# First hand-synchronised version of a fused masked-attention, residual and layer-norm kernel: slot plan, shared auxiliary PSUM banks and semaphore counts over five engines

A Trainium2 kernel in raw Bass, reviewed for correctness before it was run.

## The reference

~~~python
import numpy as np
import jax
import jax.numpy as jnp
def _softmax(x, axis=-1):
    return jax.nn.softmax(x, axis=axis)
def _gelu(x):
    return jax.nn.gelu(x, approximate=True)
def _silu(x):
    return jax.nn.silu(x)
def _sigmoid(x):
    return jax.nn.sigmoid(x)
def _layernorm(x, axis=-1, eps=1e-05):
    m = jnp.mean(x, axis=axis, keepdims=True)
    v = jnp.var(x, axis=axis, keepdims=True)
    return (x - m) / jnp.sqrt(v + eps)
def _scatter_add(tgt, idx, src, axis=0):
    return tgt.at[idx].add(src)
def _segment_sum(src, seg, n):
    return jax.ops.segment_sum(src, seg, n)
kernel_name = 'mk_adj_resnorm_d1_adj_r2_4d28b4'
def setup_inputs(seed: int=0):
    np.random.seed(seed)
    _w = jnp.asarray
    def _rec_inputs():
        import jax
        import jax.numpy as jnp
        _gk = jax.random.key(seed)
        x = -0.0002928 + 1 * jax.random.normal(jax.random.fold_in(_gk, 1), (8, 1024, 256), jnp.float32)
        _a = jax.random.bernoulli(jax.random.fold_in(_gk, 2), 0.0078125, (8, 1024, 1024))
        adj = _a
        return (x, adj)
    x, adj = _rec_inputs()
    def _L0_gnn_setup():
        import jax, jax.numpy as jnp
        import numpy as np
        QUERY_DIM = 256
        HEADS = 4
        DIM_HEAD = 64
        INNER = HEADS * DIM_HEAD
        B, N = (4, 1024)
        key = jax.random.key(seed)
        ks = jax.random.split(key, 6)
        s = 1.0 / np.sqrt(QUERY_DIM)
        x = jax.random.normal(ks[0], (B, N, QUERY_DIM), dtype=jnp.float32)
        adjacency_mask = jax.random.randint(ks[1], (B, N, N), 0, 2) > 0
        Wq = jax.random.normal(ks[2], (QUERY_DIM, INNER), dtype=jnp.float32) * s
        Wk = jax.random.normal(ks[3], (QUERY_DIM, INNER), dtype=jnp.float32) * s
        Wv = jax.random.normal(ks[4], (QUERY_DIM, INNER), dtype=jnp.float32) * s
        Wo = jax.random.normal(ks[5], (INNER, QUERY_DIM), dtype=jnp.float32) * (1.0 / np.sqrt(INNER))
        bo = jnp.zeros((QUERY_DIM,), dtype=jnp.float32)
        return {'x': x, 'adjacency_mask': adjacency_mask, 'Wq': Wq, 'Wk': Wk, 'Wv': Wv, 'Wo': Wo, 'bo': bo}
    _L0_gnn_all = _L0_gnn_setup()
    _L0_gnn_in = {k: v for k, v in _L0_gnn_all.items() if k in ('Wq', 'Wk', 'Wv', 'Wo', 'bo')}
    del _L0_gnn_all
    return {'x': x, 'adj': adj, 'L0_gnn_Wq': _L0_gnn_in['Wq'], 'L0_gnn_Wk': _L0_gnn_in['Wk'], 'L0_gnn_Wv': _L0_gnn_in['Wv'], 'L0_gnn_Wo': _L0_gnn_in['Wo'], 'L0_gnn_bo': _L0_gnn_in['bo']}
def reference(x, adj, L0_gnn_Wq, L0_gnn_Wk, L0_gnn_Wv, L0_gnn_Wo, L0_gnn_bo):
    import jax
    import jax.numpy as jnp
    def _L0_gnn_ref(x, adjacency_mask, Wq, Wk, Wv, Wo, bo):
        import jax, jax.numpy as jnp
        import numpy as np
        QUERY_DIM = 256
        HEADS = 4
        DIM_HEAD = 64
        INNER = HEADS * DIM_HEAD
        B, N = (4, 1024)
        scale = DIM_HEAD ** (-0.5)
        def split_heads(t):
            b, n, _ = t.shape
            return t.reshape(b, n, HEADS, DIM_HEAD).transpose(0, 2, 1, 3)
        q = split_heads(x @ Wq)
        k = split_heads(x @ Wk)
        v = split_heads(x @ Wv)
        sim = jnp.einsum('bhid,bhjd->bhij', q, k) * scale
        neg = -jnp.finfo(sim.dtype).max
        sim = jnp.where(adjacency_mask[:, None, :, :], sim, neg)
        attn = jax.nn.softmax(sim, axis=-1)
        out = jnp.einsum('bhij,bhjd->bhid', attn, v)
        out = out.transpose(0, 2, 1, 3).reshape(x.shape[0], x.shape[1], INNER)
        return out @ Wo + bo
    x = _layernorm(x + _L0_gnn_ref(x, adj, L0_gnn_Wq, L0_gnn_Wk, L0_gnn_Wv, L0_gnn_Wo, L0_gnn_bo), axis=-1)
    return x
_drawn_inputs = setup_inputs
def setup_inputs(seed=0):
    import zlib
    import numpy as np
    out = dict(_drawn_inputs(seed))
    spreads = {'L0_gnn_bo': (0.0, 0.1)}
    factors = {}
    for name, (base, spread) in spreads.items():
        noise = np.random.default_rng([zlib.crc32(name.encode()), seed]).standard_normal(out[name].shape)
        drawn = base * np.exp(spread * noise) if base else spread * noise
        out[name] = jnp.asarray(drawn.astype(out[name].dtype))
    for name, factor in factors.items():
        out[name] = (out[name] * factor).astype(out[name].dtype)
    return out
~~~

## The kernel

A first version; none has passed the check yet.

The kernel computes masked four-head attention, output projection, bias, residual and layer norm for eight batches, two heads per step. Scores use float32r matmuls on hi/lo-split queries and keys, and the row maximum enters as an extra contraction row. A static plan spreads the next step's maxima, the projections of the step after it, and the previous step's normalisation, over eight key-tile slots. PE, DVE and ACT walk the same plan, so side work shares two alternating PSUM banks, and each wait value is a formula of step and item index.

~~~python
from contextlib import ExitStack
import concourse.bass as bass
from concourse import mybir
F32 = mybir.dt.float32
F32R = mybir.dt.float32r
BF16 = mybir.dt.bfloat16
U8 = mybir.dt.uint8
ALU = mybir.AluOpType
ACT = mybir.ActivationFunctionType
AX_X = mybir.AxisListType.X
P = 128
HALF = 512
BIG = 2.0 ** 100
EPS = 1e-5
def slot_plan(pp):
    maxima = {1: [0], 2: [1], 3: [2], 4: [3, 4], 5: [5], 6: [6, 7]}
    plan = []
    for s in range(8):
        items = [("max", (i, h, f)) for i in maxima.get(s, []) for h in range(2) for f in range(2)]
        more = []
        if s == 3:
            more += [("l", 0), ("l", 1)]
        if s == 7:
            more += [("mt", 0), ("mt", 1)]
        more += [("prj", k) for k in {4: [0], 5: [1, 2], 6: [3]}.get(s, [])]
        if pp == 1:
            more += [("v", c) for c in {3: [0], 5: [1], 7: [2]}.get(s, [])]
        else:
            more += [("v", c) for c in {1: [3]}.get(s, [])]
            more += [("o", c) for c in {5: [0], 6: [1], 7: [2, 3]}.get(s, [])]
        if s == 7:
            items, more = more, []
        cuts = [[], [], [], []]
        for n, x in enumerate(items):
            cuts[n * 4 // max(len(items), 4)].append(x)
        for n, x in enumerate(more):
            cuts[3 - n % 4].append(x)
        plan.append(cuts)
    return plan
PLANS = [slot_plan(0), slot_plan(1)]
class AuxBanks:
    def __init__(self, banks):
        self.banks, self.n, self.reader = banks, 0, [None, None]
    def take(self, engine, reader):
        k = self.n % 2
        self.n += 1
        if self.reader[k] is not None:
            engine.wait_ge(*self.reader[k])
        self.reader[k] = reader
        return self.banks[k]
def masked_attention_residual_norm(nc, xt, x, adj, adjt, wq, wk, wv, wo, bo, out):
    B, N, D = x.shape
    H = 4
    DH = D // H
    PAIRS = H // 2
    T = N // P
    KT = D // P
    SCALE = DH ** -0.5
    RING = 4
    assert T == 8 and KT == 2 and DH == 64 and PAIRS == 2 and N == 2 * HALF
    xt_v = xt.rearrange("b (k p) n -> b p k n", p=P)
    x_v = x.rearrange("b (t p) d -> b p t d", p=P)
    out_v = out.rearrange("b (t p) d -> b p t d", p=P)
    adj_v = adj.rearrange("b (c t p) n -> b c p t n", p=P, t=2)
    adjt_v = adjt.rearrange("b (c t p) n -> b c p t n", p=P, t=2)
    w_v = [w.rearrange("(k p) n -> p k n", p=P) for w in (wq, wk, wv, wo)]
    with ExitStack() as ctx:
        def sb(name, shape, dt=F32):
            return ctx.enter_context(nc.sbuf_tensor(name, shape, dt))
        def psum(name, shape):
            return ctx.enter_context(nc.psum_tensor(name, shape, F32))
        def sem(name):
            return ctx.enter_context(nc.semaphore(name))
        w_sb = [sb(f"w{n}", [P, KT, D]) for n in ("q", "k", "v", "o")]
        bias_row = sb("bias_row", [P, D])
        ident = sb("ident", [P, P])
        ident0 = sb("ident0", [P, P])
        ones = sb("ones", [P, DH])
        eps = sb("eps", [P, 1])
        xt_sb = sb("xt_sb", [P, KT, N])
        adj_u8 = [sb(f"adj_u8_{i}", [P, 2, N], U8) for i in range(2)]
        mask_n = sb("mask_n", [P, T, N], BF16)
        mask_t = sb("mask_t", [P, T, N], BF16)
        q1 = [sb(f"q1_{i}", [P, 2, N], F32R) for i in range(2)]
        k1 = [sb(f"k1_{i}", [P, 2, N], F32R) for i in range(2)]
        q2 = [sb(f"q2_{i}", [P, 2, N], F32R) for i in range(2)]
        k2 = [sb(f"k2_{i}", [P, 2, N], F32R) for i in range(2)]
        hi = [sb("q_hi", [P, N], F32R), sb("k_hi", [P, N], F32R)]
        lo = [sb("q_lo", [P, N], F32R), sb("k_lo", [P, N], F32R)]
        v_sb = sb("v_sb", [P, T, D])
        probs = [sb(f"probs{i}", [P, 2, N]) for i in range(RING)]
        psums = sb("psums", [P, 2, N])
        ot = sb("ot", [P, PAIRS, N])
        rsum = sb("rsum", [P, N])
        y = sb("y", [P, T, D])
        mx = sb("mx", [P, T, 2, 2])
        m = sb("m", [P, T, 2])
        stats = sb("stats", [P, T, 6])
        mv = sb("mv", [P, T, 2])
        std = sb("std", [P, T])
        rstd = sb("rstd", [P, T])
        st = [psum(f"st{h}", [P, 2, HALF]) for h in range(2)]
        ot_ps = psum("ot_ps", [P, 2, HALF])
        aux = [psum(f"aux{i}", [P, HALF]) for i in range(2)]
        names = ("w_in bias_in xt_in adj_in0 adj_in1 x_in out_st op_in w_pool ident_set const_set sel_set "
                 "st_full pv_done max_full mt_full prj_full v_full l_full o_full "
                 "masked max_red m_done lo_done r_done n_done y_sum y_stat y_aggr y_rstd y_done "
                 "p_ready hi_done mrow_done v_ready ot_raw conv std_done sum_done xb_done")
        S = {n: sem(n) for n in names.split()}
        adj_in = [S["adj_in0"], S["adj_in1"]]
        def n_unit(s, j, h):
            return s * 16 + (2 * j + h + 1)
        def n_tile(s, j):
            return s * T + (j + 1)
        def n_max(s, i, h, f):
            return s * 32 + (4 * i + 2 * h + f + 1)
        def n_half(s, f):
            return s * 2 + (f + 1)
        def n_row(s, f):
            return s * 4 + (2 * f + 2)
        def n_prj(s, k):
            return s * 4 + (k + 1)
        def n_four(b, c):
            return b * 4 + (c + 1)
        def n_conv(b, c, transposed):
            return b * 8 + (4 * transposed + c + 1)
        def reader_of(kind, idx, b, pp):
            s = b * 2 + pp
            if kind == "max":
                return S["max_red"], n_max(s + 1, *idx)
            if kind == "mt":
                return S["mrow_done"], n_row(s + 1, idx)
            if kind == "prj":
                return S["lo_done"], n_prj(s + 2, idx)
            if kind == "v":
                return S["v_ready"], n_four(b + 1 if pp else b, idx)
            if kind == "l":
                return S["r_done"], n_half(s - 1, idx)
            return S["y_sum"], n_four(b - 1, idx)
        def present(kind, idx, b, pp, first, last):
            if kind in ("max", "mt"):
                return not (last and pp == 1)
            if kind == "prj":
                return not last
            if kind == "v":
                return not (last and pp == 1)
            if kind == "l":
                return not (first and pp == 0)
            return not first
        def drive(engine, body):
            body(0, True, False)
            with engine.Fori(1, B - 1) as b:
                body(b, False, False)
            body(B - 1, False, True)
        block = ctx.enter_context(nc.Block())
        @block.sync
        def _(sp):
            def load_adj(b, c, transposed):
                g = 4 * transposed + c
                if not (isinstance(b, int) and b == 0 and g < 2):
                    sp.wait_ge(S["conv"], b * 8 + (g - 1))
                src = (adjt_v if transposed else adj_v)[b, c]
                sp.dma_start(adj_u8[g % 2][:], src).then_inc(adj_in[g % 2], 16)
            def load_ops(s, par):
                sp.wait_ge(S["hi_done"], n_prj(s, 3))
                sp.wait_ge(S["lo_done"], n_prj(s, 3))
                if not isinstance(s, int) or s >= 2:
                    sp.wait_ge(S["st_full"], n_unit(s - 2, T - 1, 1))
                lohalf, hihalf = slice(0, DH), slice(DH, P)
                for src, dst in (
                    (hi[0][lohalf, :], q1[par][lohalf, 0]), (lo[0][lohalf, :], q1[par][hihalf, 0]),
                    (hi[1][lohalf, :], k1[par][lohalf, 0]), (hi[1][lohalf, :], k1[par][hihalf, 0]),
                    (lo[0][hihalf, :], q1[par][lohalf, 1]), (hi[0][hihalf, :], q1[par][hihalf, 1]),
                    (hi[1][hihalf, :], k1[par][lohalf, 1]), (hi[1][hihalf, :], k1[par][hihalf, 1]),
                    (hi[0][lohalf, :], q2[par][lohalf, 0]), (lo[1][lohalf, :], k2[par][lohalf, 0]),
                    (hi[0][hihalf, :], q2[par][hihalf, 1]), (lo[1][hihalf, :], k2[par][hihalf, 1]),
                ):
                    sp.dma_start(dst.bitcast(F32), src.bitcast(F32)).then_inc(S["op_in"], 16)
            def store(b):
                for f in range(2):
                    sp.wait_ge(S["y_done"], b * T + (T // 2) * (f + 1))
                    h = slice(f * T // 2, (f + 1) * T // 2)
                    sp.dma_start(out_v[b][:, h], y[:, h]).then_inc(S["out_st"], 16)
            def body(b, first, last):
                if not first:
                    pass
                if not last:
                    sp.wait_ge(S["v_full"], n_four(b, 3))
                    sp.dma_start(xt_sb[:], xt_v[b + 1]).then_inc(S["xt_in"], 16)
                    for c in range(4):
                        load_adj(b + 1, c, False)
                load_ops_next = not last
                if load_ops_next:
                    load_ops(b * 2 + 2, 0)
                if not first:
                    store(b - 1)
                    sp.wait_ge(S["out_st"], b * 32)
                sp.dma_start(y[:], x_v[b]).then_inc(S["x_in"], 16)
                if not last:
                    for c in range(4):
                        load_adj(b + 1, c, True)
                    load_ops(b * 2 + 3, 1)
            sp.dma_start(xt_sb[:], xt_v[0]).then_inc(S["xt_in"], 16)
            for n in range(4):
                sp.dma_start(w_sb[n][:], w_v[n]).then_inc(S["w_in"], 16)
            sp.dma_start(bias_row[:], bo.rearrange("(a d) -> a d", a=1).to_broadcast([P, D])).then_inc(S["bias_in"], 16)
            for c in range(4):
                load_adj(0, c, False)
            load_ops(0, 0)
            for c in range(4):
                load_adj(0, c, True)
            load_ops(1, 1)
            drive(nc.sync, body)
            store(B - 1)
            sp.wait_ge(S["out_st"], B * 32)
        @block.tensor
        def _(pe):
            banks = AuxBanks(aux)
            def scores(s, pp, j, h):
                if h == 0 and j == 0:
                    pe.wait_ge(S["mrow_done"], n_row(s, 1))
                if not (isinstance(s, int) and s == 0 and j == 0):
                    pe.wait_ge(S["p_ready"], s * 16 + (2 * j + h - 1))
                js = slice(j * P, (j + 1) * P)
                for f in range(2):
                    fs = slice(f * HALF, (f + 1) * HALF)
                    nc.tensor.matmul(st[h][:, f], k1[pp][:, h, js], q1[pp][:, h, fs], start=True, stop=False)
                for f in range(2):
                    fs = slice(f * HALF, (f + 1) * HALF)
                    last = nc.tensor.matmul(st[h][:, f], k2[pp][:, h, js], q2[pp][:, h, fs], start=False, stop=True)
                last.then_inc(S["st_full"], 1)
            def attend(s, pp, j, f):
                if f == 0:
                    pe.wait_ge(S["p_ready"], n_unit(s, j, 1))
                    if j % 2 == 0 and pp == 0:
                        pe.wait_ge(S["v_ready"], s * 2 + (j // 2 + 1))
                    if j == 0 and not (isinstance(s, int) and s == 0):
                        pe.wait_ge(S["ot_raw"], n_half(s - 1, 1))
                fs = slice(f * HALF, (f + 1) * HALF)
                for h in range(2):
                    c = (pp * 2 + h) * DH
                    last = nc.tensor.matmul(ot_ps[h * DH:(h + 1) * DH, f], v_sb[:, j, c:c + DH],
                                            probs[j % RING][:, h, fs], start=(j == 0), stop=(j == T - 1))
                if f == 1:
                    last.then_inc(S["pv_done"], 1)
            def item(kind, idx, b, pp):
                s = b * 2 + pp
                bank = banks.take(pe, reader_of(kind, idx, b, pp))
                if kind == "max":
                    i, h, f = idx
                    par = (pp + 1) % 2
                    if i == 0 and h == 0 and f == 0:
                        pe.wait_ge(S["op_in"], s * 192 + 384)
                    nc.tensor.matmul(bank[:], q1[par][:, h, i * P:(i + 1) * P], k1[par][:, h, f * HALF:(f + 1) * HALF],
                                     start=True, stop=True).then_inc(S["max_full"], 1)
                elif kind == "mt":
                    if idx == 0:
                        pe.wait_ge(S["m_done"], s + 2)
                    for t in range(4):
                        last = nc.tensor.transpose(bank[0:2, t * P:(t + 1) * P], m[:, 4 * idx + t, :], ident[:])
                    last.then_inc(S["mt_full"], 1)
                elif kind == "prj":
                    which, f = idx // 2, idx % 2
                    par = pp
                    if idx == 0 and par == 0:
                        pe.wait_ge(S["xt_in"], b * 16 + 32)
                    for k in range(KT):
                        last = nc.tensor.matmul(bank[:], w_sb[which][:, k, par * P:(par + 1) * P],
                                                xt_sb[:, k, f * HALF:(f + 1) * HALF], start=(k == 0), stop=(k == KT - 1))
                    last.then_inc(S["prj_full"], 1)
                elif kind == "v":
                    for t in range(2):
                        j = 2 * idx + t
                        for k in range(KT):
                            last = nc.tensor.matmul(bank[:, t * D:(t + 1) * D], xt_sb[:, k, j * P:(j + 1) * P],
                                                    w_sb[2][:, k, :], start=(k == 0), stop=(k == KT - 1))
                    last.then_inc(S["v_full"], 1)
                elif kind == "l":
                    if idx == 0:
                        pe.wait_ge(S["sum_done"], (s - 1) * (T - 1) + (T - 1))
                    for h in range(2):
                        last = nc.tensor.matmul(bank[h * DH:(h + 1) * DH, :], ones[:], psums[:, h, idx * HALF:(idx + 1) * HALF],
                                                start=True, stop=True)
                    last.then_inc(S["l_full"], 1)
                else:
                    if idx == 0:
                        pe.wait_ge(S["n_done"], n_half(b * 2 - 1, 1))
                    for t in range(2):
                        i = 2 * idx + t
                        for k in range(KT):
                            last = nc.tensor.matmul(bank[:, t * D:(t + 1) * D], ot[:, k, i * P:(i + 1) * P],
                                                    w_sb[3][:, k, :], start=(k == 0), stop=(k == KT - 1))
                    last.then_inc(S["o_full"], 1)
            def body(b, first, last):
                for pp in range(2):
                    s = b * 2 + pp
                    for j in range(T):
                        groups = PLANS[pp][j]
                        for g in range(4):
                            if g < 2:
                                scores(s, pp, j, g)
                            elif j > 0:
                                attend(s, pp, j - 1, g - 2)
                            elif not (first and pp == 0):
                                attend(s - 1, 1 - pp, T - 1, g - 2)
                            for kind, idx in groups[g]:
                                if present(kind, idx, b, pp, first, last):
                                    item(kind, idx, b, pp)
            pe.wait_ge(S["w_in"], 64)
            pe.wait_ge(S["xt_in"], 16)
            pe.wait_ge(S["const_set"], 2)
            for k in range(4):
                item("prj", k, -1, 0)
            for c in range(3):
                item("v", c, -1, 1)
            for k in range(4):
                item("prj", k, -1, 1)
            for i in range(T):
                for h in range(2):
                    for f in range(2):
                        item("max", (i, h, f), -1, 1)
            for f in range(2):
                item("mt", f, -1, 1)
            pe.wait_ge(S["sel_set"], 8)
            drive(nc.tensor, body)
            attend(2 * B - 1, 1, T - 1, 0)
            attend(2 * B - 1, 1, T - 1, 1)
            for f in range(2):
                item("l", f, B, 0)
            for c in range(4):
                item("o", c, B, 0)
        @block.vector
        def _(dve):
            banks = AuxBanks(aux)
            banks.reader = [None, None]
            def bank_of():
                k = banks.n % 2
                banks.n += 1
                return aux[k]
            def mask(s, j, h):
                if h == 0 and j % 2 == 0:
                    pass
                dve.wait_ge(S["st_full"], n_unit(s, j, h))
                nc.vector.tensor_tensor(out=st[h][:], in0=st[h][:],
                                        in1=mask_t[:, j, :].rearrange("p (a n) -> p a n", a=2),
                                        op=ALU.add).then_inc(S["masked"], 1)
            def norm(b, c):
                for t in range(2 * c, 2 * c + 2):
                    nc.vector.bn_stats(stats[:, t, :], y[:, t, :]).then_inc(S["y_stat"], 1)
            def finish(b):
                for t in range(T):
                    dve.wait_ge(S["y_stat"], b * T + (t + 1))
                    nc.vector.bn_aggr(mv[:, t, :], stats[:, t, :]).then_inc(S["y_aggr"], 1)
                dve.wait_ge(S["std_done"], b + 1)
                nc.vector.reciprocal(rstd[:], std[:]).then_inc(S["y_rstd"], 1)
                dve.wait_ge(S["y_rstd"], b + 1)
                for t in range(T):
                    nc.vector.tensor_scalar(y[:, t, :], y[:, t, :], mv[:, t, 0:1], rstd[:, t:t + 1],
                                            ALU.subtract, ALU.mult).then_inc(S["y_done"], 1)
            def item(kind, idx, b, pp):
                s = b * 2 + pp
                bank = bank_of()
                if kind == "max":
                    i, h, f = idx
                    if h == 0 and f == 0 and i % 2 == 0:
                        dve.wait_ge(S["conv"], n_conv(b + pp, i // 2, False))
                    dve.wait_ge(S["max_full"], n_max(s + 1, i, h, f))
                    if i == 0 and h == 0 and f == 0 and not (isinstance(s, int) and s < 0):
                        dve.wait_ge(S["m_done"], s + 1)
                    nc.vector.tensor_tensor_reduce(
                        out=bank[:], in0=bank[:], in1=mask_n[:, i, f * HALF:(f + 1) * HALF], scale=1.0,
                        scalar=-3.0e38, op0=ALU.add, op1=ALU.max, accum_out=mx[:, i, h, f:f + 1]).then_inc(S["max_red"], 1)
                    if i == T - 1 and h == 1 and f == 1:
                        dve.wait_ge(S["max_red"], n_max(s + 1, i, h, f))
                        if not (isinstance(s, int) and s < 0):
                            dve.wait_ge(S["mt_full"], n_half(s, 1))
                        nc.vector.tensor_reduce(m[:], mx[:], AX_X, ALU.max).then_inc(S["m_done"], 1)
                elif kind == "prj":
                    which, f = idx // 2, idx % 2
                    fs = slice(f * HALF, (f + 1) * HALF)
                    if idx == 0 and not (isinstance(s, int) and s < -1):
                        dve.wait_ge(S["op_in"], s * 192 + 384)
                    dve.wait_ge(S["hi_done"], n_prj(s + 2, idx))
                    nc.vector.tensor_tensor(out=lo[which][:, fs], in0=bank[:], in1=hi[which][:, fs].bitcast(F32),
                                            op=ALU.subtract).then_inc(S["lo_done"], 1)
                elif kind == "l":
                    fs = slice(idx * HALF, (idx + 1) * HALF)
                    dve.wait_ge(S["l_full"], n_half(s - 1, idx))
                    if not (isinstance(s, int) and s - 1 == 0):
                        dve.wait_ge(S["n_done"], n_half(s - 2, idx))
                    nc.vector.reciprocal(rsum[:, fs], bank[:]).then_inc(S["r_done"], 1)
                    dve.wait_ge(S["r_done"], n_half(s - 1, idx))
                    dve.wait_ge(S["ot_raw"], n_half(s - 1, idx))
                    nc.vector.tensor_tensor(out=ot[:, 1 - pp, fs], in0=ot[:, 1 - pp, fs], in1=rsum[:, fs],
                                            op=ALU.mult).then_inc(S["n_done"], 1)
                elif kind == "o":
                    if idx == 0:
                        dve.wait_ge(S["xb_done"], b)
                    dve.wait_ge(S["o_full"], n_four(b - 1, idx))
                    ys = y[:, 2 * idx:2 * idx + 2, :]
                    nc.vector.tensor_tensor(out=ys, in0=bank[:].rearrange("p (t d) -> p t d", t=2), in1=ys,
                                            op=ALU.add).then_inc(S["y_sum"], 1)
                    dve.wait_ge(S["y_sum"], n_four(b - 1, idx))
                    norm(b - 1, idx)
                    if idx == 3:
                        finish(b - 1)
            def body(b, first, last):
                for pp in range(2):
                    s = b * 2 + pp
                    for j in range(T):
                        for g in range(4):
                            if g < 2:
                                if g == 0 and pp == 0 and j % 2 == 0:
                                    dve.wait_ge(S["conv"], n_conv(b, j // 2, True))
                                mask(s, j, g)
                            for kind, idx in PLANS[pp][j][g]:
                                if present(kind, idx, b, pp, first, last):
                                    item(kind, idx, b, pp)
            dve.wait_ge(S["ident_set"], 1)
            for par in range(2):
                nc.vector.memset(q2[par][DH:P, 0, :].bitcast(F32), 0.0).then_inc(S["sel_set"], 1)
                nc.vector.memset(q2[par][0:DH, 1, :].bitcast(F32), 0.0).then_inc(S["sel_set"], 1)
                nc.vector.tensor_copy(k2[par][DH:P, 0, :], ident[DH:P, DH:DH + 1].to_broadcast([DH, N])).then_inc(S["sel_set"], 1)
                nc.vector.tensor_copy(k2[par][0:DH, 1, :], ident[0:DH, 1:2].to_broadcast([DH, N])).then_inc(S["sel_set"], 1)
            for k in range(4):
                item("prj", k, -1, 0)
            for c in range(3):
                item("v", c, -1, 1)
            for k in range(4):
                item("prj", k, -1, 1)
            for i in range(T):
                for h in range(2):
                    for f in range(2):
                        item("max", (i, h, f), -1, 1)
            for f in range(2):
                item("mt", f, -1, 1)
            drive(nc.vector, body)
            for f in range(2):
                item("l", f, B, 0)
            for c in range(4):
                item("o", c, B, 0)
        @block.scalar
        def _(act):
            banks = AuxBanks(aux)
            def bank_of():
                k = banks.n % 2
                banks.n += 1
                return aux[k]
            def convert(b, c, transposed):
                g = 4 * transposed + c
                act.wait_ge(adj_in[g % 2], b * 64 + 16 * (g // 2 + 1))
                if not (isinstance(b, int) and b == 0):
                    if transposed:
                        act.wait_ge(S["masked"], n_unit(b * 2 - 1, 2 * c + 1, 1))
                    else:
                        act.wait_ge(S["max_red"], n_max(b * 2 - 1, 2 * c + 1, 1, 1))
                dst = (mask_t if transposed else mask_n)[:, 2 * c:2 * c + 2, :]
                nc.scalar.activation(dst, adj_u8[g % 2][:], ACT.Copy, bias=-BIG, scale=BIG).then_inc(S["conv"], 1)
            def exp(s, pp, j, h):
                if h == 0 and not (isinstance(s, int) and s == 0 and j < RING):
                    act.wait_ge(S["pv_done"], s * T + (j - RING + 1))
                    if j < RING:
                        act.wait_ge(S["sum_done"], s * (T - 1) + min(j - RING + T, T - 1) - (T - 1))
                    else:
                        act.wait_ge(S["sum_done"], s * (T - 1) + max(j - RING, 1))
                act.wait_ge(S["masked"], n_unit(s, j, h))
                nc.scalar.activation(probs[j % RING][:, h, :].rearrange("p (a n) -> p a n", a=2), st[h][:],
                                     ACT.Exp, scale=SCALE).then_inc(S["p_ready"], 1)
            def item(kind, idx, b, pp):
                s = b * 2 + pp
                bank = bank_of()
                if kind == "mt":
                    act.wait_ge(S["mt_full"], n_half(s + 1, idx))
                    if idx == 0 and isinstance(s, int) and s < 0:
                        act.wait_ge(S["sel_set"], 8)
                    par = (pp + 1) % 2
                    fs = slice(idx * HALF, (idx + 1) * HALF)
                    nc.scalar.mul(q2[par][DH:DH + 2, 0, fs], bank[0:2, :], -1.0).then_inc(S["mrow_done"], 1)
                    nc.scalar.mul(q2[par][0:2, 1, fs], bank[0:2, :], -1.0).then_inc(S["mrow_done"], 1)
                elif kind == "prj":
                    which, f = idx // 2, idx % 2
                    if idx == 0 and not (isinstance(s, int) and s < -1):
                        act.wait_ge(S["op_in"], s * 192 + 384)
                    act.wait_ge(S["prj_full"], n_prj(s + 2, idx))
                    nc.scalar.copy(hi[which][:, f * HALF:(f + 1) * HALF], bank[:]).then_inc(S["hi_done"], 1)
                elif kind == "v":
                    bb = b + 1 if pp else b
                    act.wait_ge(S["v_full"], n_four(bb, idx))
                    if not (isinstance(bb, int) and bb == 0):
                        act.wait_ge(S["pv_done"], n_tile(bb * 2 - 1, 2 * idx + 1))
                    nc.scalar.copy(v_sb[:, 2 * idx:2 * idx + 2, :], bank[:].rearrange("p (t d) -> p t d", t=2)).then_inc(S["v_ready"], 1)
            def deviation(b):
                act.wait_ge(S["y_aggr"], b * T + T)
                nc.scalar.activation(std[:], mv[:, :, 1], ACT.Sqrt, bias=eps[:, 0:1], scale=1.0).then_inc(S["std_done"], 1)
            def body(b, first, last):
                for pp in range(2):
                    s = b * 2 + pp
                    for j in range(T):
                        for g in range(4):
                            if g < 2:
                                exp(s, pp, j, g)
                            if g == 3 and j == 0 and not (first and pp == 0):
                                raw_step(b, pp, first)
                            for kind, idx in PLANS[pp][j][g]:
                                if present(kind, idx, b, pp, first, last):
                                    item(kind, idx, b, pp)
                        if not last:
                            if pp == 0 and j >= 4:
                                convert(b + 1, j - 4, False)
                            if pp == 1 and j % 2 == 1:
                                convert(b + 1, j // 2, True)
                        if pp == 0 and j == 7 and not first:
                            deviation(b - 1)
            def raw_step(b, pp, first):
                s = b * 2 + pp - 1
                q = 1 - pp
                act.wait_ge(S["pv_done"], n_tile(s, T - 1))
                if q == 0 and not first:
                    act.wait_ge(S["o_full"], b * 4)
                for f in range(2):
                    nc.scalar.copy(ot[:, q, f * HALF:(f + 1) * HALF], ot_ps[:, f]).then_inc(S["ot_raw"], 1)
            act.wait_ge(S["const_set"], 2)
            convert(0, 0, False)
            convert(0, 1, False)
            for k in range(4):
                item("prj", k, -1, 0)
            convert(0, 2, False)
            convert(0, 3, False)
            for c in range(3):
                item("v", c, -1, 1)
            for k in range(4):
                item("prj", k, -1, 1)
            for i in range(T * 4):
                bank_of()
            for c in range(4):
                convert(0, c, True)
            for f in range(2):
                item("mt", f, -1, 1)
            drive(nc.scalar, body)
            raw_step(B, 0, False)
            deviation(B - 1)
        @block.gpsimd
        def _(pool):
            nc.gpsimd.memset(ones[:], 1.0).then_inc(S["const_set"], 1)
            nc.gpsimd.memset(eps[:], EPS).then_inc(S["const_set"], 1)
            nc.gpsimd.memset(ident0[:], 1.0).then_inc(S["w_pool"], 1)
            pool.wait_ge(S["w_pool"], 1)
            nc.gpsimd.affine_select(out=ident[:], in_=ident0[:], compare_op=ALU.is_equal, fill=0.0, base=0,
                                    pattern=[[-1, P]], channel_multiplier=1).then_inc(S["ident_set"], 1)
            pool.wait_ge(S["bias_in"], 16)
            def body(b, first, last):
                for pp in range(2):
                    s = b * 2 + pp
                    for j in range(1, T):
                        pool.wait_ge(S["p_ready"], n_unit(s, j, 1))
                        if j == 1:
                            if not (first and pp == 0):
                                pool.wait_ge(S["l_full"], n_half(s - 1, 1))
                        else:
                            pool.wait_ge(S["sum_done"], s * (T - 1) + (j - 1))
                        in0 = probs[0] if j == 1 else psums
                        nc.gpsimd.tensor_tensor(out=psums[:], in0=in0[:], in1=probs[j % RING][:], op=ALU.add).then_inc(S["sum_done"], 1)
                    if pp == 1:
                        pool.wait_ge(S["x_in"], b * 16 + 16)
                        nc.gpsimd.tensor_tensor(out=y[:], in0=y[:], in1=bias_row[:].rearrange("p (a d) -> p a d", a=1).to_broadcast([P, T, D]),
                                                op=ALU.add).then_inc(S["xb_done"], 1)
            drive(nc.gpsimd, body)
_OUT = ((8, 1024, 256), "float32")
def kernel(x, adj, L0_gnn_Wq, L0_gnn_Wk, L0_gnn_Wv, L0_gnn_Wo, L0_gnn_bo):
    import numpy as _np
    import concourse.bacc as _bacc
    from concourse import mybir as _mybir
    from concourse.bass_utils import run_bass_kernel_spmd as _run
    nc = _bacc.Bacc("TRN2", target_bir_lowering=False, num_devices=1)
    x, adj = _np.asarray(x), _np.asarray(adj).view(_np.uint8)
    sent = {
        "xt": x.transpose(0, 2, 1), "x": x, "adj": adj, "adjt": adj.transpose(0, 2, 1),
        "wq": L0_gnn_Wq, "wk": L0_gnn_Wk, "wv": L0_gnn_Wv, "wo": L0_gnn_Wo, "bo": L0_gnn_bo,
    }
    arrays, args = {}, []
    for name, a in sent.items():
        a = _np.ascontiguousarray(a)
        arrays[f"in_{name}_dram"] = a
        args.append(nc.dram_tensor(f"in_{name}_dram", a.shape, _mybir.dt.from_np(a.dtype), kind="ExternalInput").ap())
    args.append(nc.dram_tensor("out_0_dram", _OUT[0], _mybir.dt.from_np(_np.dtype(_OUT[1])), kind="ExternalOutput").ap())
    masked_attention_residual_norm(nc, *args)
    r = _run(nc, [arrays], core_ids=[0])
    return r.results[0]["out_0_dram"]
~~~

## The check

The check is the build for the chip, then a run in the instruction-level simulator with its race detector on. The run must end, and the outputs must be finite and agree with the reference within bounds. The ways it can end:

A. it passes
B. a data race: two accesses to the same memory (SBUF, PSUM or DRAM) that nothing orders, a PSUM bank conflict among them
C. a semaphore race: a wait that different increments can meet, or an increment or clear that is not ordered with a wait and can change what the wait sees
D. deadlock or hang: instructions wait on each other for ever, whether the build finds the cycle, the simulator stops, or the run times out
E. NaN or inf turns up in an output or on the way
F. wrong values: finite, but they differ from the reference by more than the check allows
G. a read of memory that was never written or still holds another tile's data, or an access out of bounds
H. the build refuses the kernel: no space, an operand or instruction that the hardware rules do not allow, or a check of the builder such as low-precision accumulation
I. the chip stops the program with an error

## The review, before the run

**Space.** SBUF adds up to about 203 KiB per partition: q1/k1/q2/k2 64, masks 32, probs 32, the rest about 75. The Trainium skill's SBUF page leaves about 208. PSUM is st 4 + ot_ps 2 + aux 2, exactly 8 banks.

**Prologue.** `op_in` grows by 192 per `load_ops`. The second load waits for `hi_done` 8, and that ACT copy itself waited for `op_in` 192, so increments of two loads cannot mix. `adj_u8` is refilled only after `conv`. `mask_n` reads wait on `n_conv`. The zero and one-hot rows are covered by `sel_set` 8, and `ident` reaches PE through `m_done`. All three engines count 45 auxiliary items (4+3+4+32+2), so bank parity agrees. No race or unwritten read found.

**Scores, mask, exp.** `scores` waits `p_ready >= s*16+2j+h-1`, which is the exp that freed `st[h]`. The mask waits `st_full` and exp waits `masked`. Reuse of `probs` waits both `pv_done` and `sum_done`; at j=4 these are 1 and 1, which is right. Safe.

**Numerics.** A density of 1/128 leaves a few rows empty. There m is -2^100, the extra row adds +2^100, the mask takes it away, and exp(0)=1 gives the reference's uniform row. No NaN.

**Plan order against index counts (least trust).** Secondary items are placed by `cuts[3 - n % 4].append(x)`, so the first goes to group 3 and the second to group 2. Groups run 0 to 3, so two such items in one slot execute in reverse. Slot 5 has `5: [1, 2]`, so PE, ACT and DVE run `prj` 2 in group 2 and `prj` 1 in group 3. The waits assume ascending index: `n_prj(s, k)` returns `s * 4 + (k + 1)`.

With numbers, for b=0, pp=0, s=0:
- The prologue leaves `prj_full`, `hi_done` and `lo_done` at 8. Slot 4's `prj` 0 makes each 9.
- In slot 5 group 2, PE issues max(5,1,0) and then `prj` 2. `prj_full` becomes 10.
- ACT's `prj` 2 waits `prj_full >= n_prj(2, 2)` = 11 and stops.
- DVE's `prj` 2 waits `hi_done >= 11` and stops.
- In group 3, PE runs max(5,1,1), whose bank DVE has released. It then reaches `prj` 1, whose bank was last given to `prj` 2. `take` waits for that reader, `lo_done >= 11`.

PE waits for DVE, DVE for ACT, and ACT for the `prj` 1 increment PE has not issued. No other engine increments these semaphores. SP also stops in `load_ops(2, 0)`, which needs `hi_done` 12. The cycle is closed in the first batch.

The same reversal hits slot 3, where l 1 runs before l 0. DVE would wait `l_full` for both halves while PE waits `r_done` of l 1 before issuing l 0. The `sum_done` wait, guarded by `if idx == 0`, would also come after l 1 has read `psums`. That is first reached at s=1, after the slot-5 stop. Slot 7 swaps `more` into `items` and stays in order.

**Later doubt.** `AuxBanks.reader` crosses the `Fori` boundary. Trips after the first reuse body(0)'s constant waits, and the last body waits on an expression of the loop register after the loop. This could trouble the builder or hang later; the loop body's even item count does keep bank parity.

**Builder rules.** Each vector instruction has at most one PSUM tensor input. GpSimd touches no PSUM, and DMA goes through F32 bitcasts, so there is no cast on SP. Matmul outputs fit one bank and start at partitions 0 or 64. The remaining risks are float32r operands filled through F32 views and the leaked loop register.

Chances: A 1%, B 4%, C 2%, D 82%, E 1%, F 1%, G 2%, H 6%, I 1%.
Forecast: D

## The result

The version deadlocked.

~~~text
DeadlockException: Deadlock detected!
simulate(): machine quiescent with 46 timeline(s) still parked — deadlock:
  core 0 I-109: parked on SemWait { wait: SyncWait { sync_type: semaphore, id: 136, ant_name: Some("conv"), wait_mode: sem_ge_imm, wait_value: Some(10), wait_reg: None }, receive_overhead_ns: 0 }
  core 0 I-2244: parked on SemWait { wait: SyncWait { sync_type: semaphore, id: 132, ant_name: Some("hi_done"), wait_mode: sem_ge_imm, wait_value: Some(11), wait_reg: None }, receive_overhead_ns: 7 }
  core 0 I-2246: parked on DeviceAcquire { device: Engine { engine: DVE, component: WAIT_STAGE }, role: OTHER, parts: DeviceParts { mask: 65535, mode: 0 } }
  core 0 I-2248: parked on DeviceAcquire { device: Engine { engine: DVE, component: WAIT_STAGE }, role: OTHER, parts: DeviceParts { mask: 65535, mode: 0 } }
  core 0 I-2250: parked on DeviceAcquire { device: Engine { engine: DVE, component: WAIT_STAGE }, role: OTHER, parts: DeviceParts { mask: 65535, mode: 0 } }
  core 0 I-3392: parked on SemWait { wait: SyncWait { sync_type: semaphore, id: 116, ant_name: Some("prj_full"), wait_mode: sem_ge_imm, wait_value: Some(11), wait_reg: None }, receive_overhead_ns: 8 }
  core 0 I-3394: parked on DeviceAcquire { device: Engine { engine: Activation, component: WAIT_STAGE }, role: OTHER, parts: DeviceParts { mask: 65535, mode: 0 } }
  core 0 I-3396: parked on DeviceAcquire { device: Engine { engine: Activation, component: WAIT_STAGE }, role: OTHER, parts: DeviceParts { mask: 65535, mode: 0 } }
  core 0 I-4077: parked on SemWait { wait: SyncWait { sync_type: semaphore, id: 131, ant_name: Some("p_ready"), wait_mode: sem_ge_imm, wait_value: Some(14), wait_reg: None }, receive_overhead_ns: 8 }
  core 0 I-4431: parked on DeviceAcquire { device: Engine { engine: DVE, component: WAIT_STAGE }, role: OTHER, parts: DeviceParts { mask: 65535, mode: 0 } }
  core 0 I-570: parked on DeviceAcquire { device: Engine { engine: PE, component: WAIT_STAGE }, role: OTHER, parts: DeviceParts { mask: 65535, mode: 0 } }
  core 0 I-570: parked on SemWait { wait: SyncWait { sync_type: semaphore, id: 123, ant_name: Some("lo_done"), wait_mode: sem_ge_imm, wait_value: Some(11), wait_reg: None }, receive_overhead_ns: 29 }
  core 0 I-571: parked on DeviceAcquire { device: Engine { engine: PE, component: WAIT_STAGE }, role: OTHER, parts: DeviceParts { mask: 65535, mode: 0 } }
  core 0 I-573: parked on DeviceAcquire { device: Engine { engine: PE, component: WAIT_STAGE }, role: OTHER, parts: DeviceParts { mask: 65535, mode: 0 } }
[cut]
~~~

## The repair

A later version passed the same check. Against the failing version:

~~~diff
--- before.py
+++ after.py
@@ -34,7 +34,7 @@
         for n, x in enumerate(items):
             cuts[n * 4 // max(len(items), 4)].append(x)
         for n, x in enumerate(more):
-            cuts[3 - n % 4].append(x)
+            cuts[4 - len(more) + n].append(x)
         plan.append(cuts)
     return plan
 PLANS = [slot_plan(0), slot_plan(1)]
@@ -102,7 +102,7 @@
         st = [psum(f"st{h}", [P, 2, HALF]) for h in range(2)]
         ot_ps = psum("ot_ps", [P, 2, HALF])
         aux = [psum(f"aux{i}", [P, HALF]) for i in range(2)]
-        names = ("w_in bias_in xt_in adj_in0 adj_in1 x_in out_st op_in w_pool ident_set const_set sel_set "
+        names = ("w_in bias_in xt_in adj_in0 adj_in1 x_in out_st op_in w_pool apart ident_set const_set sel_set "
                  "st_full pv_done max_full mt_full prj_full v_full l_full o_full "
                  "masked max_red m_done lo_done r_done n_done y_sum y_stat y_aggr y_rstd y_done "
                  "p_ready hi_done mrow_done v_ready ot_raw conv std_done sum_done xb_done")
@@ -152,13 +152,17 @@
             with engine.Fori(1, B - 1) as b:
                 body(b, False, False)
             body(B - 1, False, True)
+        def wait_apart(engine, semaphore, value):
+            engine.wait_ge(semaphore, value)
+            if not isinstance(value, int):
+                engine.sem_inc(S["apart"], 1)
         block = ctx.enter_context(nc.Block())
         @block.sync
         def _(sp):
             def load_adj(b, c, transposed):
                 g = 4 * transposed + c
                 if not (isinstance(b, int) and b == 0 and g < 2):
-                    sp.wait_ge(S["conv"], b * 8 + (g - 1))
+                    wait_apart(sp, S["conv"], b * 8 + (g - 1))
                 src = (adjt_v if transposed else adj_v)[b, c]
                 sp.dma_start(adj_u8[g % 2][:], src).then_inc(adj_in[g % 2], 16)
             def load_ops(s, par):
@@ -178,14 +182,12 @@
                     sp.dma_start(dst.bitcast(F32), src.bitcast(F32)).then_inc(S["op_in"], 16)
             def store(b):
                 for f in range(2):
-                    sp.wait_ge(S["y_done"], b * T + (T // 2) * (f + 1))
+                    wait_apart(sp, S["y_done"], b * T + (T // 2) * (f + 1))
                     h = slice(f * T // 2, (f + 1) * T // 2)
                     sp.dma_start(out_v[b][:, h], y[:, h]).then_inc(S["out_st"], 16)
             def body(b, first, last):
-                if not first:
-                    pass
                 if not last:
-                    sp.wait_ge(S["v_full"], n_four(b, 3))
+                    wait_apart(sp, S["v_full"], n_four(b, 3))
                     sp.dma_start(xt_sb[:], xt_v[b + 1]).then_inc(S["xt_in"], 16)
                     for c in range(4):
                         load_adj(b + 1, c, False)
@@ -194,7 +196,7 @@
                     load_ops(b * 2 + 2, 0)
                 if not first:
                     store(b - 1)
-                    sp.wait_ge(S["out_st"], b * 32)
+                    wait_apart(sp, S["out_st"], b * 32)
                 sp.dma_start(y[:], x_v[b]).then_inc(S["x_in"], 16)
                 if not last:
                     for c in range(4):
@@ -338,8 +340,6 @@
                 banks.n += 1
                 return aux[k]
             def mask(s, j, h):
-                if h == 0 and j % 2 == 0:
-                    pass
                 dve.wait_ge(S["st_full"], n_unit(s, j, h))
                 nc.vector.tensor_tensor(out=st[h][:], in0=st[h][:],
                                         in1=mask_t[:, j, :].rearrange("p (a n) -> p a n", a=2),
@@ -348,8 +348,8 @@
                 for t in range(2 * c, 2 * c + 2):
                     nc.vector.bn_stats(stats[:, t, :], y[:, t, :]).then_inc(S["y_stat"], 1)
             def finish(b):
+                wait_apart(dve, S["y_stat"], b * T + T)
                 for t in range(T):
-                    dve.wait_ge(S["y_stat"], b * T + (t + 1))
                     nc.vector.bn_aggr(mv[:, t, :], stats[:, t, :]).then_inc(S["y_aggr"], 1)
                 dve.wait_ge(S["std_done"], b + 1)
                 nc.vector.reciprocal(rstd[:], std[:]).then_inc(S["y_rstd"], 1)
@@ -364,9 +364,9 @@
                     i, h, f = idx
                     if h == 0 and f == 0 and i % 2 == 0:
                         dve.wait_ge(S["conv"], n_conv(b + pp, i // 2, False))
-                    dve.wait_ge(S["max_full"], n_max(s + 1, i, h, f))
                     if i == 0 and h == 0 and f == 0 and not (isinstance(s, int) and s < 0):
                         dve.wait_ge(S["m_done"], s + 1)
+                    wait_apart(dve, S["max_full"], n_max(s + 1, i, h, f))
                     nc.vector.tensor_tensor_reduce(
                         out=bank[:], in0=bank[:], in1=mask_n[:, i, f * HALF:(f + 1) * HALF], scale=1.0,
                         scalar=-3.0e38, op0=ALU.add, op1=ALU.max, accum_out=mx[:, i, h, f:f + 1]).then_inc(S["max_red"], 1)
~~~

## Which parts matter

Each of these was run through the same check:

- only the part of the repair at lines 37 to 37 (from `cuts[3 - n % 4].append(x)`) of the failing version: passed the check
- only the part of the repair at lines 105 to 155 (from `names = ("w_in bias_in xt_in adj_in0 adj_in1 x_in out_st op_in w_pool `) of the failing version: deadlocked, as before

## Why

**The fault.** `slot_plan` lists the entries of each kind in a slot's `more` in ascending order, then, except in slot 7, places them with `cuts[3 - n % 4].append(x)`. The first entry goes to group 3, the second to group 2, the third to group 1. The engines walk the groups from 0 to 3, so two entries placed this way run in reverse.

The wait values assume ascending order. `n_prj` returns `s * 4 + (k + 1)`, so the wait for item `k` counts items 0 to `k` as already done.

**The arithmetic, first body, b=0, pp=0, slot 5.** The `more` list there is `prj` 1, `prj` 2, `o` 0, and `present` drops the `o` item because the body is the first. `prj` 1 lands in group 3 and `prj` 2 in group 2.

The prologue runs eight `prj` items and slot 4 runs `prj` 0. That leaves `prj_full`, `hi_done` and `lo_done` at 9.

Code order of the side items in groups 2 and 3 on each engine:

- PE: max(5,1,0), `prj` 2, max(5,1,1), `prj` 1.
- ACT: `prj` 2, then `prj` 1.
- DVE: max(5,1,0), `prj` 2, max(5,1,1), `prj` 1.

PE issues `prj` 2 and `prj_full` becomes 10. ACT's `prj` 2 waits for `prj_full` 11. DVE's `prj` 2 waits for `hi_done` 11.

PE's max(5,1,1) takes the bank of max(5,1,0), which DVE has already released. PE's `prj` 1 takes the bank of `prj` 2, so `take` waits for that reader: `lo_done` 11.

The increment that would bring `prj_full` to 11 belongs to PE's `prj` 1, which stands behind this wait. So PE waits for DVE's `prj` 2, DVE for ACT's, and ACT for PE's `prj` 1. Nothing else increments these three semaphores.

The message prints all three waits with value 11: `lo_done` on I-570, `hi_done` on I-2244 and `prj_full` on I-3392. Two more waits are consequences:

- `conv` at 10 is SP in `load_adj(1, 3, False)`, since 8 + 2 = 10; DVE's wait for the same value, `n_conv(1, 1, False)`, stands in step s=1, which DVE had not reached. ACT stopped before `convert(1, 1, False)`, so `conv` is 9.
- `p_ready` at 14 is Pool's `n_unit(0, 6, 1)`. Slot 6 never began on ACT.

**The repair.** `cuts[4 - len(more) + n].append(x)` still fills the late groups, but in ascending order. In slot 5 of pp 0, `prj` 1 goes to group 1, `prj` 2 to group 2 and `o` 0 to group 3. Execution order then matches the counts. This cures the cycle itself; the line removes no wait.

That line alone passed the check, so it is sufficient. It also straightens slot 3, where `l` 1 ran before `l` 0. By the code that would have stopped the kernel again at s=1, but the slot-5 stop hid it (not run).

**The other lines.** The part at lines 105 to 155 alone deadlocked as before. It only adds a semaphore name and defines `wait_apart`, without a call to it. The calls to `wait_apart`, the merged `y_stat` wait in `finish`, the moved `max_full` wait and the deleted `pass` branches were not run by themselves. Since line 37 alone passed, none of them is needed to pass this check. The evidence does not settle what they were for.

## On a chip

The fault would hang a chip too: each engine has its own instruction stream and here three streams wait on each other's semaphores, with no other increment in the code to free them. This rests on the code and on the Trainium skill's "Debugging Trainium Hangs" page, which lists an unsatisfiable set of semaphore waits as a cause of hangs; no chip run is shown.

## The review in hindsight

The review was right in letter and cause. The deciding step was to read `cuts[3 - n % 4].append(x)` as an execution order and put it beside `s * 4 + (k + 1)`. It then ran slot 5 with numbers, down to the bank that `prj` 1 has to take. Its predicted waits for the cycle, `prj_full`, `hi_done` and `lo_done` all at 11, are among the waits the tool printed.

One detail was wrong. It said "SP also stops in `load_ops(2, 0)`, which needs `hi_done` 12". SP never got there. In `body` the four `load_adj(b + 1, c, False)` calls come first, and the one for c=3 waits for `conv` 10. ACT raises `conv` to 10 only at the end of slot 5, which it never reached. The printed `conv` wait of 10 shows this. SP is a bystander either way, so the verdict does not change.

The trouble feared from bank readers and the loop register across `Fori` did not show in the check: with only line 37 changed, the kernel passed. The constant waits that the review described are still in the code.

## What to carry to other kernels

Where a wait value is computed from an item's index as a count of the items up to it, check that the items are issued in index order. When a static plan places the work, write out the order it gives for every slot that holds two or more items of one kind. Engines that share one plan can agree on order and bank parity and still deadlock, because the order disagrees with the counts. A first deadlock can hide a second of the same kind, so check every list that the same placement line serves.
